# A change to a kernel

A Trainium2 kernel in raw Bass. Each change is traced through the code before it is run; then its result is given, and at the end why.

## The inputs

The reference program's inputs, by name, type and shape:

~~~text
x: float32 [4, 512, 128]
ctx_1024: float32 [4, 154, 128]
mask_Bx1xSxS2_ik1: int32 [4, 1, 512, 154]
L0_attn_Wk: float32 [128, 128]
L0_attn_Wq: float32 [128, 128]
L0_attn_Wv: float32 [128, 128]
L0_xattn_wq: float32 [128, 128]
L0_xattn_bq: float32 [128]
L0_xattn_wk: float32 [128, 128]
L0_xattn_bk: float32 [128]
L0_xattn_wv: float32 [128, 128]
L0_xattn_bv: float32 [128]
L0_xattn_wo: float32 [128, 128]
L0_xattn_bo: float32 [128]
L0_ffn_Wq: float32 [128, 128]
L0_ffn_bq: float32 [128]
L0_ffn_Wk: float32 [128, 128]
L0_ffn_bk: float32 [128]
L0_ffn_Wv: float32 [128, 128]
L0_ffn_bv: float32 [128]
L0_ffn_Wo: float32 [128, 128]
L0_ffn_bo: float32 [128]
L0_ffn_Wg: float32 [128, 8]
L0_ffn_bg: float32 [8]
L0_ffn_W1: float32 [8, 128, 512]
L0_ffn_b1: float32 [8, 512]
L0_ffn_W2: float32 [8, 512, 128]
L0_ffn_b2: float32 [8, 128]
L0_ffn_g1: float32 [128]
L0_ffn_be1: float32 [128]
L0_ffn_g2: float32 [128]
L0_ffn_be2: float32 [128]
~~~

## The kernel

This version passes the check below. Parts that the changes do not touch are left out, as marked.

~~~python
from contextlib import ExitStack
import numpy as np
import concourse.bass as bass
from concourse import mybir
F32 = mybir.dt.float32
F32R = mybir.dt.float32r
BF16 = mybir.dt.bfloat16
I32 = mybir.dt.int32
ALU = mybir.AluOpType
ACT = mybir.ActivationFunctionType
AX = mybir.AxisListType
P = 128
B = 4
S = 512
T = S // P
D = 128
# ... lines 17 to 19 left out
G = H // HG
# ... lines 21 to 23 left out
NE = 8
FF = 512
FC = FF // P
NJ = NE * FC
# ... lines 28 to 32 left out
ROW_XBQ, ROW_XBK, ROW_FBQ, ROW_FBK, ROW_G1, ROW_BE1 = range(NJ, NJ + 6)
NROWS = NJ + 6
COL_FBQR, COL_FBKR = NROWS, NROWS + 1
VEC_XBV, VEC_XBO, VEC_FBV, VEC_FBO, VEC_G2, VEC_BE2 = range(6)
def shape_constants():
# ... lines 38 to 64 left out
    misc[:, 8:8 + T * NE] = np.tile(NE - np.arange(NE), T)[None, :]
    return dict(eye=eye, tri=tri, sel=sel, rep=rep, rot=rot, cos=cos, sin=sin, misc=misc)
class Own:
# ... lines 68 to 70 left out
        self.n += 1
        return ins.then_inc(self.sem, 1)
    def wait(self):
# ... lines 74 to 96 stand in the diff
        if name == label:
            return range(n, n + count)
        n += count
# ... lines 100 to 122 stand in the diff
        def sb(name, shape, dt=F32):
            return stack.enter_context(nc.sbuf_tensor(name, shape, dt))
        def sem(name):
# ... lines 126 to 137 left out
        rank = misc[:, 8:8 + T * NE].rearrange("p (t e) -> p t e", t=T)
# ... lines 139 to 143 left out
        wg = sb("wg", [P, NE])
        w1 = sb("w1", [P, NE, FF])
        w2 = sb("w2", [P, NJ, D])
        b2 = sb("b2", [NE, D])
        cols = sb("cols", [P, NROWS + 2])
        vecs = sb("vecs", [P, 6, D])
        bg = sb("bg", [P, NE])
# ... lines 151 to 198 left out
        x2 = sb("x2", [P, T, D])
# ... lines 200 to 202 left out
        gt = sb("gt", [P, 10, T, NE])
        gs = sb("gs", [P, 9, T])
        comb = sb("comb", [P, T, NE])
        combT = sb("combT", [NE, S])
# ... lines 207 to 211 left out
        banks = stack.enter_context(nc.psum_tensor("banks", [P, 8, 512], F32))
        bank = [banks[:, i, :] for i in range(8)]
        k = {name: sem(name) for name in (
# ... lines 215 to 224 left out
            "x_s1", "x_max", "x_q2_mm", "x_q2_act", "x_q2_dve", "x_s2", "x_exp", "x_st", "x_expt", "x_av", "x_ot",
            "o_turned", "on_ready", "on_turned", "onT_ready", "o_proj", "x2b_ready", "hat3b_ready",
            "f_proj", "f_vp", "f_rope", "f_full", "f_hi", "f_lo", "f_v", "f_st_mm", "f_qst0", "f_st", "f_s1", "f_max",
            "f_q2_mm", "f_q2", "f_s2", "f_exp", "f_av", "f_ot", "f_ot3",
            "g_logits", "g_biased", "g_shift", "g_exp", "g_comb", "g_turned", "combT_ready", "comb_stored", "comb_loaded",
            "h_ready", "h_act", "y_part", "y_scaled", "rT_added", "r_turned", "end_hat", "end_scaled",
# ... lines 231 to 233 left out
        def bc(v):
            return vecs[:, v, :].unsqueeze(1).to_broadcast([P, T, D])
        def blk(hh):
# ... lines 237 to 243 stand in the diff
            first = P if t == 1 else 0
            return bank[A_BANKS[t]][:, first:first + (t + 1) * P]
        def diagonal(hh):
# ... lines 247 to 250 left out
        def _(sp):
# ... lines 252 to 255 left out
            loads = [
# ... lines 257 to 264 left out
                (rows[ROW_B1:NJ, :], w["L0_ffn_b1"].rearrange("e (c p) -> (e c) p", p=P)),
# ... lines 266 to 273 left out
            expert_loads = [
                (w1[:], w["L0_ffn_W1"].rearrange("e d f -> d e f")),
                (w2[:], w["L0_ffn_W2"].rearrange("e (c p) d -> p (e c) d", p=P)),
            ]
            assert len(loads) == N_LOADS
# ... lines 279 to 285 left out
            def load_batch(b):
                if b < B:
                    sp.wait_ge(k["a_done"], b)
                    load_x(b)
                    sp.wait_ge(k["c_turned"], b)
                    load_ctx(b)
                    sp.wait_ge(k["mb_ready"], b)
                    load_mask(b)
            def load_comb(p, e):
                if NE * p + e:
                    sp.wait_ge(k["y_scaled"], NE * p + e)
                sp.dma_start(combB[:], comb_dram[p, e].partition_broadcast(P)).then_inc(k["comb_loaded"], 16)
# ... lines 298 to 301 left out
                sp.dma_start(dst, src).then_inc(k["loaded"], 16)
            load_ctx(0)
            load_mask(0)
# ... lines 305 to 318 stand in the diff
        @block.gpsimd
        def _(pool):
            for tile in (kbd, ktail, nm):
# ... lines 322 to 330 left out
            def rstd_of(n, b):
                pool.wait_ge(k[f"ln_var{n}"], b + 1)
                pool.tensor_tensor(rstd[:, n, :], ve[:, n, :], exponent, ALU.pow).then_inc(k[f"ln_rstd{n}"], 1)
            def add_experts(p, label):
                if p < 0:
                    return
                for e in gap_experts(label):
                    if p == B - 1 and e == NE - 1:
                        continue
                    pool.wait_ge(k["y_scaled"], NE * p + e + 1)
                    if e == 0:
                        if p:
                            pool.wait_ge(k["r_turned"], p)
                        pool.tensor_tensor(rT[:], x1T[:, p % 2, :], ys[:], ALU.add).then_inc(k["rT_added"], 1)
                    else:
                        pool.wait_ge(k["rT_added"], NE * p + e)
                        pool.tensor_tensor(rT[:], rT[:], ys[:], ALU.add).then_inc(k["rT_added"], 1)
            def tail(p):
                n = p + 1
                add_experts(p - 1, "ta")
                if n < B:
                    rstd_of(1, n)
                    pool.tensor_tensor(xab[:], xa[:], bc(VEC_XBO), ALU.add).then_inc(k["xab_ready"], 1)
                add_experts(p - 1, "tb")
                add_experts(p - 1, "tc")
                if p >= 0:
                    rstd_of(3, p)
                add_experts(p - 1, "td")
                add_experts(p - 1, "te")
                add_experts(p - 1, "tf")
            def gate_exp(p):
                pool.wait_ge(k["g_shift"], p + 1)
                pool.tensor_tensor(gs[:, 6, :], euler[:], gs[:, 5, :], ALU.pow).then_inc(k["g_exp"], 1)
            def end(p):
                pool.wait_ge(k["end_hat"], T * (p + 1))
# ... lines 366 to 383 stand in the diff
                pool.tensor_tensor(x2b[:, n % 2], x2[:], bc(VEC_BE2), ALU.add).then_inc(k["x2b_ready"], 1)
# ... lines 385 to 391 stand in the diff
            tail(-1)
            for n in range(B):
# ... lines 394 to 401 stand in the diff
        def _(act):
            def gelus(p, label):
                if p < 0:
                    return
                for j in gap_chunks(label):
                    act.wait_ge(k["h_ready"], NJ * p + j + 1)
                    if j >= 2:
                        act.wait_ge(k["y_part"], NJ * p + j - 1)
                    elif p:
                        act.wait_ge(k["y_part"], NJ * p)
                    act.activation(hT[:, j % 2, :], bank[h_bank(j)], ACT.Gelu,
                                   bias=cols[:, ROW_B1 + j:ROW_B1 + j + 1]).then_inc(k["h_act"], 1)
# ... lines 414 to 421 left out
            def a_probs_turned(n):
                if n:
                    act.wait_ge(k["f_av"], T * G * n)
                for t in range(T):
                    act.wait_ge(k["a_turned"], T * n + max(t, 1) + 1)
                    act.activation(pTa[:, t, 0:(t + 1) * P], a_scores(t), ACT.Copy).then_inc(k["a_probsT"], 1)
            def tail(p):
# ... lines 429 to 433 left out
                gelus(p - 1, "ta")
                gelus(p - 1, "tb")
                if after:
                    act.wait_ge(k["on_turned"], 2 * p + 2)
                    act.activation(onT[:], bank[4], ACT.Copy).then_inc(k["onT_ready"], 1)
                if ahead:
                    act.wait_ge(k["c_turned"], n + 1)
                    act.activation(ctxT[:], bank[0][:, 0:KC], ACT.Copy).then_inc(k["ctxT_ready"], 1)
                    act.wait_ge(k["m_turned"], n + 1)
                    act.activation(mT[:], bank[2].bitcast(BF16)[:, 0:S], ACT.Copy).then_inc(k["mT_ready"], 1)
                    act.activation(mTt[0:KT0, :], bank[2].bitcast(BF16)[0:KT0, S:2 * S], ACT.Copy).then_inc(k["mT_ready"], 1)
                gelus(p - 1, "tc")
# ... lines 446 to 449 left out
                gelus(p - 1, "td")
                if ahead:
# ... lines 452 to 456 left out
                    act.activation(hatT[:], bank[4], ACT.Copy).then_inc(k["ln_T1"], 1)
                gelus(p - 1, "te")
# ... lines 459 to 465 left out
                gelus(p - 1, "tf")
                if ahead:
                    for g in (0, 2):
                        act.wait_ge(k["x_qst_mm"], G * n + g + 1)
                        act.activation(qst[:, g, :], bank[XQ_BANKS[g]], ACT.Copy).then_inc(k["x_qst"], 1)
            def comb_turned(p):
# ... lines 472 to 488 stand in the diff
                    if g >= 2:
# ... lines 490 to 500 stand in the diff
                act.activation(onT[:], bank[0], ACT.Copy).then_inc(k["onT_ready"], 1)
                gelus(p, "w2")
                gelus(p, "w3")
                act.wait_ge(k["ln_turned2"], n + 1)
                act.activation(hatT[:], bank[0], ACT.Copy).then_inc(k["ln_T2"], 1)
                gelus(p, "w4")
                gelus(p, "w5a")
                act.wait_ge(k["f_full"], 2 * n + 1)
                act.activation(qhi[:], rope_f[:, 0, :], ACT.Copy).then_inc(k["f_hi"], 1)
# ... lines 510 to 518 stand in the diff
                    act.activation(qst[:, g, :], bank[ST_BANKS[2 * g]], ACT.Copy).then_inc(k["f_st"], 1)
                    act.wait_ge(k["f_st_mm"], 2 * (G * b + g) + 2)
                    act.activation(kst[:, g, :], bank[ST_BANKS[2 * g + 1]], ACT.Identity, bias=ones_row).then_inc(k["f_st"], 1)
# ... lines 522 to 529 stand in the diff
                    for c in range(T):
                        for i in range(2):
                            act.wait_ge(k["f_s2"], NEXP * b + (g * T + c) * 2 + i + 1)
# ... lines 533 to 538 left out
                        if g and c == 0:
                            act.wait_ge(k["f_av"], T * G * b + g * T)
                            act.activation(ot[:, g - 1, :], bank[3], ACT.Copy).then_inc(k["f_ot"], 1)
            tail(-1)
            for n in range(B):
# ... lines 544 to 549 stand in the diff
        def _(dve):
            own = Own(dve, k["dve_own"])
            dve.wait_ge(k["front_loaded"], 16 * N_FRONT_LOADS)
# ... lines 553 to 574 left out
            def scale_experts(p, label):
                if p < 0:
                    return
                for e in gap_experts(label):
                    dve.wait_ge(k["y_part"], NJ * p + FC * (e + 1))
                    dve.wait_ge(k["comb_loaded"], 16 * (NE * p + e + 1))
                    if p or e:
                        dve.wait_ge(k["rT_added"], NE * p + e)
                    dve.tensor_tensor(ys[:], bank[Y_BANK], combB[:], ALU.mult).then_inc(k["y_scaled"], 1)
# ... lines 584 to 608 left out
            def tail(p):
# ... lines 610 to 617 left out
                scale_experts(p - 1, "ta")
# ... lines 619 to 635 left out
                scale_experts(p - 1, "tb")
                scale_experts(p - 1, "tc")
# ... lines 638 to 668 left out
                scale_experts(p - 1, "td")
                scale_experts(p - 1, "te")
# ... lines 671 to 674 left out
                scale_experts(p - 1, "tf")
# ... lines 676 to 679 left out
                if after:
                    gate_step(p, 0)
            def per_token(i):
                return gs[:, i, :].unsqueeze(2).to_broadcast([P, T, NE])
            def gate_step(p, i):
                flat = lambda j: gt[:, j]
                if i == 0:
                    dve.wait_ge(k["g_logits"], p + 1)
                    dve.tensor_tensor(flat(2), bank[3][:, 0:T * NE].rearrange("p (t e) -> p t e", e=NE),
                                      bg[:].unsqueeze(1).to_broadcast([P, T, NE]), ALU.add).then_inc(k["g_biased"], 1)
# ... lines 690 to 694 left out
                elif i == 2:
                    own.inc(dve.tensor_tensor(flat(3), flat(2), per_token(1), ALU.is_equal))
                elif i == 3:
                    own.inc(dve.tensor_tensor(flat(5), flat(3), rank, ALU.mult))
                elif i == 4:
                    own.inc(dve.reduce_max(gs[:, 2, :], flat(5), AX.X))
                elif i == 5:
                    own.inc(dve.tensor_tensor(flat(4), flat(5), per_token(2), ALU.is_equal))
                elif i == 6:
                    own.inc(dve.scalar_tensor_tensor(flat(8), flat(4), NEG, flat(2), ALU.mult, ALU.add))
                elif i == 7:
                    own.inc(dve.reduce_max(gs[:, 3, :], flat(8), AX.X))
                elif i == 8:
                    dve.tensor_tensor(gs[:, 5, :], gs[:, 3, :], gs[:, 1, :], ALU.subtract).then_inc(k["g_shift"], 1)
                    own.inc(dve.tensor_tensor(flat(6), flat(8), per_token(3), ALU.is_equal))
                elif i == 9:
                    own.inc(dve.tensor_tensor(flat(9), flat(6), rank, ALU.mult))
                elif i == 10:
                    own.inc(dve.reduce_max(gs[:, 4, :], flat(9), AX.X))
                elif i == 11:
                    own.inc(dve.tensor_tensor(flat(7), flat(9), per_token(4), ALU.is_equal))
                elif i == 12:
                    dve.wait_ge(k["g_exp"], p + 1)
                    own.inc(dve.tensor_scalar(gs[:, 0, :], gs[:, 6, :], 1.0, None, ALU.add))
                elif i == 13:
                    own.inc(dve.reciprocal(gs[:, 7, :], gs[:, 0, :]))
                elif i == 14:
                    own.inc(dve.tensor_tensor(gs[:, 8, :], gs[:, 6, :], gs[:, 7, :], ALU.mult))
                    own.inc(dve.tensor_tensor(flat(0), flat(4), per_token(7), ALU.mult))
                elif i == 15:
# ... lines 725 to 727 left out
            def end_step(p, i):
                rows_in = bank[Y_BANK].rearrange("p (t d) -> p t d", t=T)
                if i == 0:
                    dve.wait_ge(k["r_turned"], p + 1)
                    ln_stats(4, rows_in)
                elif i == 1:
                    ln_moments(4)
                else:
# ... lines 736 to 762 stand in the diff
                dve.wait_ge(k["x_kbd_dve"], 2 * (n + 1))
# ... lines 764 to 780 stand in the diff
                scale_experts(p, "w1")
                scale_experts(p, "w2")
                dve.wait_ge(k["xab_ready"], n + 1)
                dve.wait_ge(k["o_proj"], 2 * n + 1)
                own.inc(dve.tensor_tensor(x2[:].rearrange("p t d -> p (t d)"), bank[4],
                                          xab[:].rearrange("p t d -> p (t d)"), ALU.add))
                own.wait()
                ln_stats(2, x2)
                ln_moments(2)
                scale_experts(p, "w3")
                ln_rows(2, n, x2, hat3, k["ln_hat2"])
                scale_experts(p, "w4")
# ... lines 793 to 802 left out
                scale_experts(p, "w5a")
                scale_experts(p, "w5b")
                for i, hi, lo in ((0, qhi, qlo), (1, khi, klo)):
                    dve.wait_ge(k["f_hi"], 2 * n + i + 1)
                    dve.tensor_tensor(lo[:], rope_f[:, i, :], hi[:], ALU.subtract).then_inc(k["f_lo"], 1)
# ... lines 808 to 813 stand in the diff
                        dve.wait_ge(k["f_s1"], H * T * b + (g * T + t) * HG + hh + 1)
                        dve.tensor_reduce(nm[:, t, g, BLK * hh:BLK * hh + 1], bank[s1_bank(g, t, hh)],
# ... lines 816 to 821 stand in the diff
                dve.tensor_tensor(vf[:].rearrange("p t h c -> p (t h) c")[:, :, 0:DH],
                                  bank[3].rearrange("p (n d) -> p n d", d=DH),
                                  vecs[:, VEC_FBV, :].unsqueeze(1).to_broadcast([P, T, D]).rearrange("p t (h d) -> p t h d", d=DH),
# ... lines 825 to 860 left out
            tail(-1)
            for n in range(B):
# ... lines 863 to 875 stand in the diff
            end_step(B - 1, 2)
            dve.wait_ge(k["end_hat"], T * B)
# ... lines 878 to 882 left out
        def _(pe):
            pe.wait_ge(k["front_loaded"], 16 * N_FRONT_LOADS)
            def keep_warm(n, i):
                for _ in range(n):
                    pe.matmul(bank[i], eye_r[:], sel_r[:, 0].rearrange("p g q -> p (g q)"), start=True, stop=True)
# ... lines 888 to 898 stand in the diff
            def down(p, j):
                e, c = divmod(j, FC)
                if c == 0:
                    if e:
                        pe.wait_ge(k["y_scaled"], NE * p + e)
                    elif p:
                        pe.wait_ge(k["end_hat"], T * p)
                pe.wait_ge(k["h_act"], NJ * p + j + 1)
                pe.matmul(bank[Y_BANK], w2[:, FC * e + c, :], hT[:, j % 2, :], start=(c == 0),
                          stop=(c == FC - 1)).then_inc(k["y_part"], 1)
            def experts(p, label):
                if p < 0:
                    keep_warm(4 * len(gap_chunks(label)), H_BANKS[0])
                    return
                downs = gap_downs(label)
                for j in gap_chunks(label):
                    up(p, j)
                    if j - 1 in downs:
                        down(p, j - 1)
                if downs and (label in MOE_FLUSH or label == "all"):
                    down(p, downs[-1])
# ... lines 920 to 1007 left out
            def gate_logits(p):
                pe.wait_ge(k["ln_T3"], p + 1)
                for t in range(T):
                    ins = pe.matmul(bank[3][:, t * NE:(t + 1) * NE], x1T[:, p % 2, t * P:(t + 1) * P], wg[:], start=True, stop=True)
                ins.then_inc(k["g_logits"], 1)
            def turn_comb(p, i):
                pe.wait_ge(k["g_comb"], p + 1)
                for t in range(T):
                    ins = pe.transpose(bank[i][0:NE, t * P:(t + 1) * P], comb[:, t, :], eye[:])
                ins.then_inc(k["g_turned"], 1)
            def end_rows(p):
                tokens = lambda t: slice(t * P, (t + 1) * P)
                if p < B - 1:
                    pe.wait_ge(k["rT_added"], NE * (p + 1))
                    for t in range(T):
                        pe.matmul(bank[Y_BANK][:, tokens(t)], rT[:, tokens(t)], eye[:], start=(t == 0),
                                  stop=False, skip_group_check=True)
                    for t in range(T):
                        ins = pe.matmul(bank[Y_BANK][:, tokens(t)], combT[:, tokens(t)], b2[:], start=False,
                                        stop=True, skip_group_check=True)
                else:
                    pe.wait_ge(k["y_scaled"], NE * (p + 1))
                    for t in range(T):
                        pe.matmul(bank[Y_BANK][:, tokens(t)], combT[:, tokens(t)], b2[:], start=(t == 0),
                                  stop=False, skip_group_check=True)
                    for t in range(T):
                        pe.matmul(bank[Y_BANK][:, tokens(t)], ys[:, tokens(t)], eye[:], start=False,
                                  stop=False, skip_group_check=True)
                    pe.wait_ge(k["rT_added"], NE * (p + 1) - 1)
                    for t in range(T):
                        ins = pe.matmul(bank[Y_BANK][:, tokens(t)], rT[:, tokens(t)], eye[:], start=False,
                                        stop=True, skip_group_check=True)
                ins.then_inc(k["r_turned"], 1)
            def tail(p):
# ... lines 1042 to 1047 left out
                experts(p - 1, "ta")
# ... lines 1049 to 1060 left out
                experts(p - 1, "tb")
# ... lines 1062 to 1066 left out
                experts(p - 1, "tc")
# ... lines 1068 to 1071 left out
                experts(p - 1, "td")
# ... lines 1073 to 1075 left out
                experts(p - 1, "te")
# ... lines 1077 to 1081 left out
                    turn_rows(3, p, on, 3)
                experts(p - 1, "tf")
                if ahead:
# ... lines 1085 to 1107 stand in the diff
                    for h, i in enumerate((a, c)):
# ... lines 1109 to 1124 stand in the diff
                    ins.then_inc(k["x_q2_mm"], 1)
                def x_sums(g):
# ... lines 1127 to 1133 stand in the diff
                                  stop=False, skip_group_check=True)
                    pe.matmul(acc, vxt[:, g, :], pxt[:, g % 2, :], start=False, stop=True,
                              skip_group_check=True).then_inc(k["x_av"], 1)
                for g in range(G):
                    for i in range(2):
# ... lines 1139 to 1152 stand in the diff
                        ins.then_inc(k["x_s2"], 1)
                    if g:
# ... lines 1155 to 1165 stand in the diff
                for t in range(T):
                    turn_heads(t, X_HEAD_BANKS[t])
                experts(p, "w1")
                turn_normalised(n, 0, 0)
                experts(p, "w2")
                project_heads(n, 0, wx[:, 3, :], 4)
                experts(p, "w3")
                turn_rows(2, n, hat3, 0)
                experts(p, "w4")
                pe.wait_ge(k["ln_T2"], n + 1)
                for i in range(2):
                    pe.matmul(bank[1 + 2 * i], wf[:, i, :], hatT[:], start=True, stop=True).then_inc(k["f_proj"], 1)
# ... lines 1178 to 1187 stand in the diff
                if i % 2:
                    ins.then_inc(k["f_st_mm"], 1)
            def self_attention(b):
# ... lines 1191 to 1200 left out
                    pe.matmul(bank[s1_bank(g, t, hh)], qst[blk(hh), g, t * P:(t + 1) * P], kst[blk(hh), g, :],
                              start=True, stop=True).then_inc(k["f_s1"], 1)
                def q2(g):
# ... lines 1204 to 1209 stand in the diff
                                        stop=(t == T - 1), skip_group_check=True)
                    ins.then_inc(k["f_q2_mm"], 1)
                def s2(g, c, i):
# ... lines 1213 to 1215 left out
                    if i == 0 and (g < G - 1 or b == B - 1):
                        keep_warm(1, 4)
# ... lines 1218 to 1231 left out
                pe.wait_ge(k["f_st"], (2 * G - 1) * b + 1)
                pe.wait_ge(k["f_qst0"], b + 1)
                for t in range(T):
                    for i in range(2):
# ... lines 1236 to 1257 stand in the diff
                        ga, ta = divmod((g + 1) * T + c + 1, T)
                        for i in range(2):
                            if i and g * T + c == 0:
                                pe.wait_ge(k["f_st"], (2 * G - 1) * (b + 1))
# ... lines 1262 to 1267 left out
                            if ga < G:
                                s1(ga, ta, 2 * i)
                                s1(ga, ta, 2 * i + 1)
# ... lines 1271 to 1278 left out
                        if g == G - 1 and b + 1 < B:
# ... lines 1280 to 1282 left out
                            elif c == 1:
                                front_keys_queries(b + 1)
                            elif c == 2:
# ... lines 1286 to 1300 left out
            pe.wait_ge(k["setup_done"], 1)
            tail(-1)
            for n in range(B):
# ... lines 1304 to 1314 stand in the diff
    "L0_ffn_bk", "L0_ffn_Wv", "L0_ffn_bv", "L0_ffn_Wo", "L0_ffn_bo", "L0_ffn_Wg", "L0_ffn_bg", "L0_ffn_W1",
    "L0_ffn_b1", "L0_ffn_W2", "L0_ffn_b2", "L0_ffn_g1", "L0_ffn_be1", "L0_ffn_g2", "L0_ffn_be2",
]
def kernel(**inputs):
# ... lines 1319 to 1332 left out
    comb = nc.dram_tensor("gate_weights", (B, NE, S), F32, kind="Internal").ap()
# ... lines 1334 to 1337 left out
~~~

## The check

Each version is built for the chip and then run in the instruction-level simulator with its race detector on. The run must end, and the outputs must be finite and agree with the reference within bounds. A version can fail by a data race, a semaphore race, a deadlock, NaN or inf, wrong values, a read of memory that it has not written, or a refusal by the build. The simulator fills memory that was never written with NaN and refuses most reads of bytes that still belong to an earlier tile.

## Change 1, to the kernel above

~~~diff
--- before.py
+++ after.py
@@ -74,23 +74,25 @@
         if self.n:
             self.eng.wait_ge(self.sem, self.n)
 H_BANKS, Y_BANK = (6, 5), 7
-SINGLE_BANK = 4
 NEXP = 2 * G * T
 PAIRS = ((0, 1), (4, 5), (2, 3))
 UNITS = [(t, g) for t in range(T) for g in range(G)]
-COMB_POS = 12
 RING = 3
 RING_ORDER = [(0, t, hh) for t in range(T) for hh in range(HG)]
 for _g in range(G):
     _next = [(_g + 1, t, hh) for t in range(T) for hh in range(HG) if _g + 1 < G]
     RING_ORDER += _next[:2] + [(_g,)] + _next[2:]
-ST_BANKS = (3, 4, 5, 6, 7, 4, 5, 6)
+ST_BANKS = (3, 4, 5, 3, 4, 5, 6, 7)
 N_FRONT_LOADS = 6
 N_LOADS = 16 + 6 + 7
-MOE_GAPS = (("x0", 0), ("x1", 1), ("x2", 1), ("x3", 1), ("xq", 1),
-            ("w0", 1), ("w1", 1), ("w2", 2), ("w3", 4), ("w4", 2), ("w5a", 2), ("w5b", 2), ("w6", 2),
-            ("ta", 1), ("tb", 2), ("tc", 2), ("td", 3), ("te", 2), ("tf", 2))
-MOE_FLUSH = ("w6", "tf")
+MOE_GAPS = (("w0", 2), ("w1", 2), ("w2", 2), ("w3", 3), ("w4", 2), ("w5a", 2), ("w5b", 2), ("w6", 1), ("w7", 0),
+            ("o0", 1), ("o1", 1), ("o2", 1), ("o3", 1),
+            ("ta", 1), ("tb", 2), ("tc", 2), ("td", 2), ("te", 1), ("tf", 0),
+            ("x0", 1), ("x1", 1), ("x2", 1), ("x3", 1), ("xq", 0))
+MOE_FLUSH = ("w7", "o3", "xq")
+X_GAPS = ("x0", "x1", "x2", "x3", "xq")
+X_GAP_AT = {3: "x0", 7: "x1", 11: "x2", 15: "x3"}
+ONE_H_BANK = ("o0", "o1", "o2", "o3", "x0", "x1", "x2", "x3")
 def gap_chunks(label):
     n = 0
     for name, count in MOE_GAPS:
@@ -100,23 +102,30 @@
     assert label == "all" and n == NJ, (label, n)
     return range(NJ)
 def gap_downs(label):
-    js = gap_chunks(label)
-    flush = label in MOE_FLUSH or label == "all"
-    prior = js.start > 0 and not any(gap_chunks(f).stop == js.start for f in MOE_FLUSH)
-    first = js.start - 1 if prior else js.start
-    return range(first, js.stop if flush else max(js.stop - 1, first))
+    if label == "all":
+        return range(NJ)
+    done = 0
+    for name, count in MOE_GAPS:
+        n = gap_chunks(name).stop
+        upto = n if name in MOE_FLUSH else max(n - 1, done)
+        if name == label:
+            return range(done, upto)
+        done = upto
 def gap_experts(label):
     return [j // FC for j in gap_downs(label) if j % FC == FC - 1]
 def h_bank(j):
-    return H_BANKS[0] if j < SINGLE_BANK else H_BANKS[j % 2]
+    for label in ONE_H_BANK:
+        if j in gap_chunks(label):
+            return H_BANKS[0]
+    return H_BANKS[j % 2]
+def h_free(j):
+    return max([i + 1 for i in range(j) if h_bank(i) == h_bank(j)], default=0)
+EXPERTS_BEFORE_F = gap_chunks("o3").stop // FC
+assert EXPERTS_BEFORE_F * FC == gap_chunks("o3").stop
 def s1_bank(g, t, hh):
     return RING_ORDER.index((g, t, hh)) % RING
 def q2_bank(g):
     return RING_ORDER.index((g,)) % RING
-def unit_pos(u):
-    return u + (u >= COMB_POS)
-def units_done_at(pos):
-    return min(len(UNITS), pos + 1 - (pos >= COMB_POS))
 def build(nc, x, ctx_in, mask, w, consts, comb_dram, out):
     stack = ExitStack()
     with stack:
@@ -237,7 +246,7 @@
             return slice(BLK * hh, BLK * (hh + 1))
         A_BANKS = (1, 1, 2, 0)
         XQ_BANKS = (1, 2, 4, 5)
-        XQ2_BANKS = (2, 3, 0, 1)
+        XQ2_BANKS = (4, 5, 2, 3)
         X_SUM_BANKS = (3, 3, 3, 0)
         X_HEAD_BANKS = (4, 1, 2, 3)
         def a_scores(t):
@@ -305,14 +314,15 @@
             for dst, src in expert_loads:
                 sp.dma_start(dst, src).then_inc(k["experts_loaded"], 16)
             load_batch(1)
+            load_batch(2)
             for p in range(B):
                 sp.wait_ge(k["combT_ready"], p + 1)
                 sp.dma_start(comb_dram[p], combT[:]).then_inc(k["comb_stored"], 16)
                 sp.wait_ge(k["comb_stored"], 16 * (p + 1))
-                load_comb(p, 0)
-                load_batch(p + 2)
-                for e in range(1, NE):
+                for e in range(NE):
                     load_comb(p, e)
+                    if e == EXPERTS_BEFORE_F:
+                        load_batch(p + 3)
                 sp.wait_ge(k["out_ready"], p + 1)
                 sp.dma_start(out[p].rearrange("(t p) d -> p t d", p=P), outb[:]).then_inc(k["out_stored"], 16)
             sp.wait_ge(k["out_stored"], 16 * B)
@@ -366,18 +376,19 @@
                 pool.tensor_tensor(outb[:], outb[:], bc(VEC_G2), ALU.mult).then_inc(k["end_scaled"], 1)
                 pool.wait_ge(k["end_scaled"], p + 1)
                 pool.tensor_tensor(outb[:], outb[:], x2b[:, p % 2], ALU.add).then_inc(k["out_ready"], 1)
+            def finish(p):
+                rstd_of(4, p)
+                end(p)
             def cross(n):
                 p = n - 1
-                if p >= 1:
-                    rstd_of(4, p - 1)
+                for label in X_GAPS:
+                    add_experts(p - 1, label)
+                if n + 1 < B:
+                    rstd_of(0, n + 1)
                 if p >= 0:
                     gate_exp(p)
                 if p >= 1:
-                    end(p - 1)
-                for label in ("x0", "x1", "x2", "x3", "xq"):
-                    add_experts(p, label)
-                if n + 1 < B:
-                    rstd_of(0, n + 1)
+                    finish(p - 1)
                 for label in ("w0", "w1", "w2"):
                     add_experts(p, label)
                 rstd_of(2, n)
@@ -385,7 +396,7 @@
                 add_experts(p, "w3")
                 pool.wait_ge(k["ln_turned2"], n + 1)
                 pool.tensor_tensor(hat3[:], hat3[:], bc(VEC_FBO), ALU.add).then_inc(k["hat3b_ready"], 1)
-                for label in ("w4", "w5a", "w5b", "w6"):
+                for label in ("w4", "w5a", "w5b", "w6", "w7", "o0", "o1", "o2", "o3"):
                     add_experts(p, label)
             rstd_of(0, 0)
             pool.wait_ge(k["loaded"], 16 * N_LOADS)
@@ -394,8 +405,9 @@
                 cross(n)
                 tail(n)
             gate_exp(B - 1)
-            rstd_of(4, B - 2)
-            end(B - 2)
+            for label in X_GAPS:
+                add_experts(B - 2, label)
+            finish(B - 2)
             add_experts(B - 1, "all")
             rstd_of(4, B - 1)
         @block.scalar
@@ -472,17 +484,11 @@
                 act.wait_ge(k["g_turned"], p + 1)
                 if p:
                     act.wait_ge(k["comb_stored"], 16 * p)
-                bnk = PAIRS[COMB_POS % 3][0] if p < B - 1 else 0
-                act.activation(combT[:], bank[bnk][0:NE, :], ACT.Copy).then_inc(k["combT_ready"], 1)
+                act.activation(combT[:], bank[H_BANKS[0]][0:NE, :], ACT.Copy).then_inc(k["combT_ready"], 1)
             def cross(n):
                 p = n - 1
-                gelus(p, "x0")
-                gelus(p, "x1")
-                gelus(p, "x2")
-                if p >= 0:
-                    comb_turned(p)
-                gelus(p, "x3")
-                gelus(p, "xq")
+                for label in X_GAPS:
+                    gelus(p - 1, label)
                 act.wait_ge(k["x_q2_mm"], G * n + 1)
                 act.activation(q2st[:, 0, :], bank[XQ2_BANKS[0]], ACT.Copy).then_inc(k["x_q2_act"], 1)
                 for g in range(G):
@@ -490,11 +496,13 @@
                         act.wait_ge(k["x_av"], G * n + g - 1)
                     for i in range(2):
                         act.wait_ge(k["x_s2"], 2 * G * n + 2 * g + i + 1)
-                        a = PAIRS[1 - i][0]
+                        a = PAIRS[i][0]
                         act.activation(px[:, g % 2, 2 * i:2 * i + 2, :], banks[:, a:a + 2, :], ACT.Exp,
                                        scale=SCALE_H).then_inc(k["x_exp"], 1)
                     act.wait_ge(k["x_st"], G * n + g + 1)
                     act.activation(pxt[:, g % 2, :], bank[2], ACT.Exp, scale=SCALE_H).then_inc(k["x_expt"], 1)
+                if p >= 0:
+                    comb_turned(p)
                 gelus(p, "w0")
                 gelus(p, "w1")
                 act.wait_ge(k["on_turned"], 2 * n + 1)
@@ -510,9 +518,9 @@
                 gelus(p, "w5b")
                 act.wait_ge(k["f_full"], 2 * n + 2)
                 act.activation(khi[:], rope_f[:, 1, :], ACT.Copy).then_inc(k["f_hi"], 1)
+                gelus(p, "w6")
                 act.wait_ge(k["f_st_mm"], 2 * G * n + 2)
                 act.activation(kst[:, 0, :], bank[ST_BANKS[1]], ACT.Identity, bias=ones_row).then_inc(k["f_st"], 1)
-                gelus(p, "w6")
             def self_attention(b):
                 def copy_stacks(g):
                     act.wait_ge(k["f_st_mm"], 2 * (G * b + g) + 1)
@@ -522,8 +530,12 @@
                 def copy_q2(g):
                     act.wait_ge(k["f_q2_mm"], G * b + g + 1)
                     act.activation(q2st[:, g, :], bank[q2_bank(g)], ACT.Copy).then_inc(k["f_q2"], 1)
+                gelus(b - 1, "o0")
+                gelus(b - 1, "o1")
                 copy_stacks(1)
                 copy_stacks(2)
+                gelus(b - 1, "o2")
+                gelus(b - 1, "o3")
                 copy_q2(0)
                 copy_stacks(3)
                 for g in range(G):
@@ -544,6 +556,8 @@
                 cross(n)
                 self_attention(n)
                 tail(n)
+            for label in X_GAPS:
+                gelus(B - 2, label)
             comb_turned(B - 1)
             gelus(B - 1, "all")
         @block.vector
@@ -736,27 +750,18 @@
                     if p:
                         dve.wait_ge(k["out_stored"], 16 * p)
                     ln_rows(4, p, rows_in, outb, k["end_hat"])
-            GATE_STEPS = ((1,), (2, 3), (4, 5), (6,), (7, 8), (9, 10), (11,), (12, 13), (14,), (15, 16))
-            END_STEPS = {0: 0, 1: 1, 3: 2}
             def cross(n):
                 p = n - 1
                 for u, (t, g) in enumerate(UNITS):
-                    pos = unit_pos(u)
-                    a = PAIRS[pos % 3][0]
+                    a = PAIRS[u % 3][0]
                     dve.wait_ge(k["x_s1"], len(UNITS) * n + u + 1)
                     dve.tensor_reduce(
                         nm[:, t, g, :].rearrange("p (b h c) -> p b h c", b=2, h=2)[:, :, :, 0],
                         banks[:, a:a + 2, 0:2 * KC].rearrange("p b (h k) -> p b h k", h=2),
                         AX.X, ALU.max, negate=True).then_inc(k["x_max"], 1)
-                    if p >= 1 and u in END_STEPS:
-                        end_step(p - 1, END_STEPS[u])
-                    if p >= 0 and u < len(GATE_STEPS):
-                        for i in GATE_STEPS[u]:
-                            gate_step(p, i)
-                    for label, at in (("x0", 4), ("x1", 8), ("x2", 12)):
-                        if u == at:
-                            scale_experts(p, label)
-                for g in (2, 3, 1):
+                    if u in X_GAP_AT:
+                        scale_experts(p - 1, X_GAP_AT[u])
+                for g in range(1, G):
                     dve.wait_ge(k["x_q2_mm"], G * n + g + 1)
                     dve.tensor_copy(q2st[:, g, :], bank[XQ2_BANKS[g]]).then_inc(k["x_q2_dve"], 1)
                 dve.wait_ge(k["x_kbd_act"], 2 * (n + 1))
@@ -764,17 +769,21 @@
                 for hh in range(HG):
                     dve.tensor_copy(ktail[blk(hh), :, BLK * hh:BLK * hh + KT0],
                                     kbd[blk(hh), :, hh, P:KC]).then_inc(k["x_ktail"], 1)
-                scale_experts(p, "x3")
-                scale_experts(p, "xq")
+                scale_experts(p - 1, "xq")
                 if n + 1 < B:
                     dve.wait_ge(k["x_loaded"], 16 * (n + 2))
                     ln_stats(0, xin)
                     ln_moments(0)
                 for g in range(G):
+                    if p >= 0:
+                        for i in ((1, 2, 3, 4, 5), (6, 7, 8, 9, 10, 11), (12, 13, 14, 15, 16), ())[g]:
+                            gate_step(p, i)
                     dve.wait_ge(k["x_av"], G * n + g + 1)
                     dve.tensor_copy(ot[:, g, :], bank[X_SUM_BANKS[g]]).then_inc(k["x_ot"], 1)
                     if g == 0 and n + 1 < B:
                         ln_rows(0, n + 1, xin, hat1, k["ln_hat0"])
+                    if g and p >= 1:
+                        end_step(p - 1, g - 1)
                 scale_experts(p, "w0")
                 for t in range(T):
                     normalise_heads(t, n, 0, X_HEAD_BANKS[t])
@@ -808,6 +817,7 @@
                 dve.wait_ge(k["f_st_mm"], 2 * G * n + 1)
                 dve.tensor_copy(qst[:, 0, :], bank[ST_BANKS[0]]).then_inc(k["f_qst0"], 1)
                 scale_experts(p, "w6")
+                scale_experts(p, "w7")
             def self_attention(b):
                 def row_maxima(g, t):
                     for hh in range(HG):
@@ -816,6 +826,8 @@
                                           AX.X, ALU.max, negate=True).then_inc(k["f_max"], 1)
                 for t in range(T):
                     row_maxima(0, t)
+                for label in ("o0", "o1", "o2", "o3"):
+                    scale_experts(b - 1, label)
                 row_maxima(1, 0)
                 row_maxima(1, 1)
                 dve.wait_ge(k["f_vp"], b + 1)
@@ -863,13 +875,12 @@
                 cross(n)
                 self_attention(n)
                 tail(n)
-            end_step(B - 2, 0)
-            for i in range(1, 9):
+            for i in range(1, 17):
                 gate_step(B - 1, i)
-            end_step(B - 2, 1)
-            end_step(B - 2, 2)
-            for i in range(9, 17):
-                gate_step(B - 1, i)
+            for label in X_GAPS:
+                scale_experts(B - 2, label)
+            for i in range(3):
+                end_step(B - 2, i)
             scale_experts(B - 1, "all")
             end_step(B - 1, 0)
             end_step(B - 1, 1)
@@ -888,11 +899,12 @@
             def up(p, j):
                 e, c = divmod(j, FC)
                 if j:
-                    pe.wait_ge(k["h_act"], NJ * p + (j if j <= SINGLE_BANK else j - 1))
+                    pe.wait_ge(k["h_act"], NJ * p + h_free(j))
                 else:
                     if p:
                         pe.wait_ge(k["h_act"], NJ * p)
                     pe.wait_ge(k["ln_T3"], p + 1)
+                    pe.wait_ge(k["combT_ready"], p + 1)
                     pe.wait_ge(k["experts_loaded"], 32)
                 pe.matmul(bank[h_bank(j)], w1[:, e, c * P:(c + 1) * P], x1T[:, p % 2, :], start=True,
                           stop=True).then_inc(k["h_ready"], 1)
@@ -1085,23 +1097,15 @@
                     x_query_stacks(n)
                 if after:
                     gate_logits(p)
-                if p >= 1:
-                    end_rows(p - 1)
             def cross(n):
                 p = n - 1
                 pe.wait_ge(k["x_qst"], G * (n + 1))
                 for u, (t, g) in enumerate(UNITS):
-                    pos = unit_pos(u)
-                    a, c = PAIRS[pos % 3]
+                    a, c = PAIRS[u % 3]
                     if u == 2 and p >= 0:
                         pe.wait_ge(k["g_biased"], p + 1)
-                    if pos >= 3:
-                        pe.wait_ge(k["x_max"], len(UNITS) * n + units_done_at(pos - 3))
-                    if pos == COMB_POS + 3 and p >= 0:
-                        pe.wait_ge(k["combT_ready"], p + 1)
-                    if pos == COMB_POS + 1 and p >= 0:
-                        pe.wait_ge(k["x_max"], len(UNITS) * n + units_done_at(COMB_POS - 3))
-                        turn_comb(p, PAIRS[COMB_POS % 3][0])
+                    if u >= 3:
+                        pe.wait_ge(k["x_max"], len(UNITS) * n + u - 2)
                     for i in (a, c):
                         pe.matmul(bank[i][:, 0:2 * KC], eye_b[:], mb[:, t, :].unsqueeze(1).to_broadcast([P, 2, KC]),
                                   start=True, stop=False, skip_group_check=True)
@@ -1109,16 +1113,15 @@
                         ins = pe.matmul(bank[i][:, 0:2 * KC], qst[:, g, t * P:(t + 1) * P], kbd[:, g, 2 * h:2 * h + 2, :],
                                         start=False, stop=True, skip_group_check=True)
                     ins.then_inc(k["x_s1"], 1)
-                    for label, at in (("x0", 3), ("x1", 7), ("x2", 11), ("x3", 15)):
-                        if u == at:
-                            experts(p, label)
+                    if u in X_GAP_AT:
+                        experts(p - 1, X_GAP_AT[u])
                 for g in range(G):
                     if g % 2 == 0:
                         pe.wait_ge(k["x_max"], len(UNITS) * n + (14, 15)[g // 2])
                     pe.matmul(bank[XQ2_BANKS[g]], eye_r[:], qst[:, g, :], start=True, stop=False, skip_group_check=True)
-                experts(p, "xq")
+                experts(p - 1, "xq")
                 pe.wait_ge(k["x_max"], len(UNITS) * (n + 1))
-                for g in (0, 2, 3, 1):
+                for g in range(G):
                     for t in range(T):
                         ins = pe.matmul(bank[XQ2_BANKS[g]][:, t * P:(t + 1) * P], nm[:, t, g, :], eye_r[:], start=False,
                                         stop=(t == T - 1), skip_group_check=True)
@@ -1127,7 +1130,9 @@
                     pe.wait_ge(k["x_exp"], 2 * (G * n + g + 1))
                     pe.wait_ge(k["x_expt"], G * n + g + 1)
                     acc = bank[X_SUM_BANKS[g]]
-                    if 0 < g < G - 1:
+                    if g == 0:
+                        pe.wait_ge(k["x_q2_dve"], 3 * n + 3)
+                    elif g < G - 1:
                         pe.wait_ge(k["x_ot"], G * n + g)
                     for hh in range(HG):
                         pe.matmul(acc[blk(hh), :], vx[:, HG * g + hh, :], px[:, g % 2, hh, :], start=True,
@@ -1139,14 +1144,14 @@
                         if g:
                             pe.wait_ge(k["x_exp"], 2 * (G * n + g - 1) + i + 1)
                         elif i:
-                            pe.wait_ge(k["x_q2_dve"], 3 * n + 2)
-                        pair = PAIRS[1 - i]
+                            pe.wait_ge(k["x_q2_dve"], 3 * n + 1)
+                        pair = PAIRS[i]
                         for q in range(2):
                             pe.matmul(bank[pair[q]], eye_b[:], mT[:], start=True, stop=False, skip_group_check=True)
                         if g == 0:
                             pe.wait_ge(k["x_q2_act"], n + 1)
-                        elif g == 1:
-                            pe.wait_ge(k["x_q2_dve"], 3 * n + 3)
+                        else:
+                            pe.wait_ge(k["x_q2_dve"], 3 * n + g)
                         for q in range(2):
                             ins = pe.matmul(bank[pair[q]], kbd[:, g, 2 * i + q, 0:P], q2st[:, g, :], start=False,
                                             stop=True, skip_group_check=True)
@@ -1155,11 +1160,16 @@
                         pe.wait_ge(k["x_expt"], G * n + g)
                     else:
                         pe.wait_ge(k["x_ktail"], HG * (n + 1))
+                        pe.wait_ge(k["x_q2_dve"], 3 * n + 2)
                     pe.matmul(bank[2], rep_b[0:BLK, :], mTt[:], start=True, stop=False, skip_group_check=True)
                     pe.matmul(bank[2], ktail[:, g, :], q2st[:, g, :], start=False, stop=True,
                               skip_group_check=True).then_inc(k["x_st"], 1)
                     if g:
                         x_sums(g - 1)
+                    if g == 1 and p >= 1:
+                        end_rows(p - 1)
+                if p >= 0:
+                    turn_comb(p, H_BANKS[0])
                 x_sums(G - 1)
                 experts(p, "w0")
                 pe.wait_ge(k["x_ot"], G * (n + 1))
@@ -1178,10 +1188,11 @@
                     pe.matmul(bank[2 + 2 * i], wfr[:, i, :], hatT[:], start=True, stop=True).then_inc(k["f_proj"], 1)
                 experts(p, "w5a")
                 experts(p, "w5b")
+                experts(p, "w6")
                 pe.wait_ge(k["f_lo"], 2 * n + 2)
                 for i in range(4):
                     stack_part(n, 0, i)
-                experts(p, "w6")
+                experts(p, "w7")
             def stack_part(b, g, i):
                 ins = pe.matmul(bank[ST_BANKS[2 * g + i // 2]], sel_r[:, i, g, :], (qhi, qlo, khi, klo)[i][:],
                                 start=(i % 2 == 0), stop=(i % 2 == 1))
@@ -1204,6 +1215,7 @@
                     wait_slot(RING_ORDER.index((g,)))
                     pe.wait_ge(k["f_max"], H * T * b + (g + 1) * H)
                     dst = bank[q2_bank(g)]
+                    keep_warm(1, q2_bank(g))
                     pe.matmul(dst, eye_r[:], qst[:, g, :], start=True, stop=False, skip_group_check=True)
                     for t in range(T):
                         ins = pe.matmul(dst[:, t * P:(t + 1) * P], nm[:, t, g, :], eye_r[:], start=False,
@@ -1236,22 +1248,23 @@
                         s1(0, t, 2 * i)
                         s1(0, t, 2 * i + 1)
                         if t in (1, 2):
-                            if t == 2 and i == 0 and b:
-                                pe.wait_ge(k["y_scaled"], NE * (b - 1) + EXPERTS_BEFORE_F)
+                            if t == 2:
+                                pe.wait_ge(k["f_st"], (2 * G - 1) * b + i + 1)
                             stack_part(b, t, 2 * i)
                             stack_part(b, t, 2 * i + 1)
-                            keep_warm(1, 3)
                         else:
-                            keep_warm(3, 3)
+                            experts(b - 1, ("o0", "o1", "o2", "o3")[i + 2 * (t == 3)])
                 pe.wait_ge(k["f_st"], (2 * G - 1) * b + 3)
                 s1(1, 0, 0)
                 s1(1, 0, 1)
                 q2(0)
                 s1(1, 0, 2)
                 s1(1, 0, 3)
+                if b:
+                    pe.wait_ge(k["y_scaled"], NE * (b - 1) + EXPERTS_BEFORE_F)
                 for i in range(4):
                     stack_part(b, 3, i)
-                pe.wait_ge(k["f_st"], (2 * G - 1) * b + 6)
+                pe.wait_ge(k["f_st"], (2 * G - 1) * b + 5)
                 for g in range(G):
                     pe.wait_ge(k["f_q2"], G * b + g + 1)
                     for c in range(T):
@@ -1304,11 +1317,12 @@
                 cross(n)
                 self_attention(n)
                 tail(n)
-            turn_comb(B - 1, 0)
+            for label in X_GAPS:
+                experts(B - 2, label)
+            end_rows(B - 2)
+            turn_comb(B - 1, H_BANKS[0])
             experts(B - 1, "all")
             end_rows(B - 1)
-EXPERTS_BEFORE_F = gap_chunks("w6").stop // FC
-assert EXPERTS_BEFORE_F * FC == gap_chunks("w6").stop
 _WEIGHTS = [
     "L0_attn_Wk", "L0_attn_Wq", "L0_attn_Wv", "L0_xattn_wq", "L0_xattn_bq", "L0_xattn_wk", "L0_xattn_bk",
     "L0_xattn_wv", "L0_xattn_bv", "L0_xattn_wo", "L0_xattn_bo", "L0_ffn_Wq", "L0_ffn_bq", "L0_ffn_Wk",
~~~

### Trace

1. The diff, hunk by hunk.
 - Constants: new `ST_BANKS`, `MOE_GAPS`, `MOE_FLUSH`, `X_GAP_AT`, `ONE_H_BANK`, `h_free` and `EXPERTS_BEFORE_F`; `gap_downs` is rewritten.
 - `XQ2_BANKS` becomes (4,5,2,3).
 - SP: `load_batch(2)` comes early, and `load_batch(p + 3)` follows comb load 5.
 - Pool: the x gaps serve `p - 1`; `finish` is added, and w7 and o0..o3 join the lists.
 - ACT: combT comes from bank 6, after the exps; `PAIRS[i]`; gelus are added in o.
 - DVE: gate and end steps move into the `g` loop of `cross`.
 - PE: `up` waits by `h_free` and on `combT_ready`; the unit, q2 and s2 waits change; `end_rows` and `turn_comb` move; o gaps, stack waits and `keep_warm(1, q2_bank(g))` change. The epilogue is reordered.

2. Gap arithmetic. The w counts 2+2+2+3+2+2+2+1+0 give 16, o gives 20, t (1+2+2+2+1+0) gives 28, x gives 32 = NJ. Downs: w0 0; w6 14; w7 15; o0 none; o1 16; o2 17; o3 18,19; te 26; tf none; x0 27; x3 30; xq 31. Every down appears once, and a flush with no chunk still runs through `down(p, downs[-1])`. `EXPERTS_BEFORE_F` = 20/4 = 5. Callers keep the order w, o, t for n-1, then x in `cross(n+1)` as p-1. The lists agree on all engines, except that ACT leaves out w7, which has no chunk.

3. Does the o gap race or stall? Chunks 16..19 use bank 6. `up(17)` needs h_act 17, `down(16)` the same, plus y_scaled 4, which DVE gives at w7. ACT runs gelu 16 and 17, stacks 1 and 2, then gelu 18 and 19. PE issues o0 and o1 at t=0, stacks at t=1 and 2, o2 and o3 at t=3. Gelu 18 needs y_part 17, from `down(16)` in o1. DVE does all `row_maxima(0, t)` before scaling expert 4, so the ring is not held up. No cycle.

4. Stack banks. g0 uses 3,4; g1 uses 5,3; g2 uses 4,5; g3 uses 6,7. Bank 5 last held chunk 15, and `down(15)` in w7 waits for its gelu. Bank 3 is rewritten after `f_qst0`. At t=2, i=0 writes bank 4 after f_st +1 (kst 0 copied), and i=1 writes bank 5 after +2 (qst 1 copied). g3 writes bank 6 after `down(19)` waited for gelu 19, and bank 7 after `y_scaled` NE*(b-1)+5. The s2 loop waits +5, then +7 at `if i and g * T + c == 0`. That suits i=0 on 4,5 and i=1 on 6,7; the s2 bank lines are left out. The V projection into bank 3 is not printed, but the stretch from the s1/stack loop to the +5 wait is, without it. If it follows that wait, kst 1 has left bank 3.

5. Cross units and q2. u=13 uses pair (4,5), u=14 (2,3), u=15 (0,1). XQ2 g=0,1 go to 4,5 after x_max 14, g=2,3 to 2,3 after 15. The s2 pair (0,1) is free at x_max 16; pair (4,5) waits for `x_q2_act` and `x_q2_dve` 3n+1; bank 2 waits 3n+2; bank 3 in `x_sums(0)` waits 3n+3. Group g≥1 waits 3n+g for its own q2st. ACT's `PAIRS[i][0]` matches PE.

6. x gaps. Expert 6 is scaled at u=3 after `down(27)` in x0; `down(28)` in x1 waits y_scaled 7 within its batch. PE reaches x0 after unit 3, whose x_max needs do not exceed units DVE has passed. Expert 7 is scaled at xq, after the q2 copies. Its `down(31)` needs gelu 31, which ACT runs before its q2 copy. Bank 7 is not touched by the units (banks 0 to 5), so the partial of expert 6 survives from te to x0.

7. SP order. `load_batch(2)` waits a_done, c_turned and mb_ready at 2; `load_batch(1)` already uses the same waits with no later guard, so they must protect the buffers by themselves. `load_batch(3)` sits after comb 5 of p=0. Comb 6 is then held until those three counts reach 3, but comb 6 is first needed at x0 in `cross(2)`, after `tail(1)` has dealt with batch 2. For p≥1 `b < B` skips it. Batch 3's x is read in `cross(2)`. No cycle appears.

8. combT and bank 6. `end_rows(p - 1)` reads combT ahead of `turn_comb(p)` on PE; the Trainium skill's tensor-engine page says matmuls complete in program order, so ACT's wait on `g_turned` also covers that read. Bank 6 is then held until `up(p, 0)` waits `combT_ready`. Bank 5 for `up(1)` has `h_free` 0, but `x_sums(3)` waited for every exp on (4,5).

9. DVE `g` loop. Steps 1..5 at g=0, 6..11 at g=1, 12..16 at g=2. Pool does `gate_exp(p)` before `finish(p - 1)`, so step 12 does not wait behind `end_hat`. `end_step` 0,1,2 fall at g=1,2,3; `end_rows` is issued at PE's g=1, and its rT_added 8p comes from xq. `turn_comb` needs g_comb from g=2, whose own x_av comes from `x_sums(2)`, issued before. `down(p, 0)` waits `end_hat` T*p before rewriting bank 7. No cycle.

10. The removed flush at tf. Chunk 27 in te is odd and not in `ONE_H_BANK`, so it uses bank 5. `down(26)` waits only h_act 27; gelu 27 is awaited at x0. Yet `x_query_stacks(n)`, after tf, writes `XQ_BANKS[3]` = 5. Formerly the tf flush waited for the last gelu. Is gelu 27 ordered before that write? It is, if the stacks consume an ACT result produced after `gelus(p - 1, "te")`; the queue page states that ScalarE is strict FIFO. ACT does have instructions between te and tf, but those lines and the waits of `x_query_stacks` are left out. `ln_T1` alone would not do, being before te. This stays open; printed lines do not show a failure.

11. Two-slot buffers. x1T slot (n-1)%2 is rewritten by tail(n+1), after the x gaps of n-1 in cross(n+1). x2b slot n%2 is read by `finish(n-2)`, and Pool writes it only after its y_scaled wait for expert 0 of n-1 in w2, which needs a comb load that SP issues after waiting for that `out_ready`. combB reload waits y_scaled.

12. Epilogue. PE: X of batch 2, `end_rows(2)`, `turn_comb(3)`, all. DVE: gate 1..16 (g_exp given first by Pool), X scaling, end steps, all. ACT and Pool follow the same order. SP reaches p=3 after out_ready 3. `keep_warm(1, q2_bank(g))` follows `wait_slot` and is overwritten by start=True.

13. Weighing. No certain fault is met. The riskiest new access is the stack write to bank 5 in `x_query_stacks` after gelu 27, which only an unprinted dependency can close; a data race is the runner-up. Among new printed accesses, bank 6 for combT is closed by `pe.wait_ge(k["combT_ready"], p + 1)`. The forecast is a pass.

Verdict before the run: it passes the check (chance of passing: 66 in 100).

### Result

The version passed the check. It also gave the right result on a Trainium2 chip.

## Why change 1 passed

A near version failed with a data race:

~~~text
PsumBankConflict: PSUM bank conflict (core 0): PE WRITE(banks) and the earlier DVE READ(banks) both use PSUM bank 2, partitions 0-31, and nothing orders them: the earlier instruction is DVE instruction #89 and engine PE is only synchronized with DVE instructions through #88.
Prior Instruction I-1692 : DVE TensorReduce wait:S[x_s1]>=15 out=[dt.float32r@nm_set+1792:[[2048, 128], [32, 4]]] in=[dt.float32@banks_set+1024:[[4096, 128], [512, 2], [154, 2], [1, 154]]] op=AluOpType.max axis=AxisListType.X negate=True  update:S[x_max]++1
[cut]
~~~

From that version to this one (the hunks that bear on the fault; 9 others are left out):

~~~diff
--- before.py
+++ after.py
@@ -243,5 +247,5 @@
         A_BANKS = (1, 1, 2, 0)
         XQ_BANKS = (1, 2, 4, 5)
-        XQ2_BANKS = (2, 3, 0, 1)
+        XQ2_BANKS = (4, 5, 2, 3)
         X_SUM_BANKS = (3, 3, 3, 0)
         X_HEAD_BANKS = (4, 1, 2, 3)
@@ -1126,5 +1131,7 @@
                     pe.wait_ge(k["x_expt"], G * n + g + 1)
                     acc = bank[X_SUM_BANKS[g]]
-                    if 0 < g < G - 1:
+                    if g == 0:
+                        pe.wait_ge(k["x_q2_dve"], 3 * n + 3)
+                    elif g < G - 1:
                         pe.wait_ge(k["x_ot"], G * n + g)
                     for hh in range(HG):
@@ -1138,12 +1145,12 @@
                             pe.wait_ge(k["x_exp"], 2 * (G * n + g - 1) + i + 1)
                         elif i:
-                            pe.wait_ge(k["x_q2_dve"], 3 * n + 2)
-                        pair = PAIRS[1 - i]
+                            pe.wait_ge(k["x_q2_dve"], 3 * n + 1)
+                        pair = PAIRS[i]
                         for q in range(2):
                             pe.matmul(bank[pair[q]], eye_b[:], mT[:], start=True, stop=False, skip_group_check=True)
                         if g == 0:
                             pe.wait_ge(k["x_q2_act"], n + 1)
-                        elif g == 1:
-                            pe.wait_ge(k["x_q2_dve"], 3 * n + 3)
+                        else:
+                            pe.wait_ge(k["x_q2_dve"], 3 * n + g)
                         for q in range(2):
                             ins = pe.matmul(bank[pair[q]], kbd[:, g, 2 * i + q, 0:P], q2st[:, g, :], start=False,
@@ -1154,4 +1161,5 @@
                     else:
                         pe.wait_ge(k["x_ktail"], HG * (n + 1))
+                        pe.wait_ge(k["x_q2_dve"], 3 * n + 2)
                     pe.matmul(bank[2], rep_b[0:BLK, :], mTt[:], start=True, stop=False, skip_group_check=True)
                     pe.matmul(bank[2], ktail[:, g, :], q2st[:, g, :], start=False, stop=True,
~~~

The place most easily broken is the handover from unit scores to query stacks. Without `COMB_POS`, `a, c = PAIRS[u % 3]` sends u=13 to banks (4,5), u=14 to (2,3) and u=15 to (0,1). PE waits `(14, 15)[g // 2]` on `x_max`, so stacks 0 and 1 follow u=13 and stacks 2 and 3 follow u=14. `XQ2_BANKS = (4, 5, 2, 3)` matches both.

The near version kept `(2, 3, 0, 1)`. Its message shows a DVE reduce that waits `S[x_s1]>=15` and writes `nm` at offset 1792 = (3·4+2)·128, that is t=3, g=2, u=14, reading from bank 2. PE had seen 14 maxima, not the fifteenth, when it wrote bank 2. Banks (0,1) after 15 would likewise miss u=15.

In the earlier kernel `unit_pos` put u=13 at position 14, pair (2,3), and u=14 at 15, pair (0,1), so the same counts fitted the old banks.

With the new banks, `x_q2_dve` 3n+1 frees bank 5, 3n+2 bank 2 and 3n+3 bank 3, as the s2, tail and `x_sums(0)` waits need. The counts come from the code; the PSUM page's rule is to guard by bank and quadrant.

The trace in hindsight. The forecast was right. Step 5 decided it: u=13 on (4,5) with `x_max` 14 and u=14 on (2,3) with 15, which is exactly what the near version got wrong. 

Step 10 rested on left-out lines: chunk 27 in bank 5 against `XQ_BANKS` entry 5. The passing run shows that the simulator found those accesses ordered, though the ordering line stays unprinted. Step 4's place for the V projection was conditional and also unprinted, and step 7 took from unseen lines where `a_done`, `c_turned` and `mb_ready` rise. The pass shows no fault at either. No second fault was claimed beyond the open doubt in step 10.

To carry over. When a change removes a slot from a rotating PSUM bank schedule, recompute which unit last uses each bank, and check that every later writer of that bank waits for that unit's count.
